# A change to a kernel

A Trainium2 kernel in raw Bass. Each change is traced through the code before it is run; then its result is given, and at the end why.

## The inputs

From the reference program:

~~~python
kernel_name = 'mk_flamingo_gated_d2_seqx_r4_679b9d'
~~~

The reference program's inputs, by name, type and shape:

~~~text
x: float32 [4, 1024, 256]
ctx_768: float32 [4, 77, 192]
g_xattn: float32 [2]
g_ffn: float32 [2]
L0_xattn_Wq: float32 [256, 256]
L0_xattn_bq: float32 [256]
L0_xattn_Wk: float32 [192, 256]
L0_xattn_bk: float32 [256]
L0_xattn_Wv: float32 [192, 256]
L0_xattn_bv: float32 [256]
L0_xattn_Wo: float32 [256, 256]
L0_xattn_bo: float32 [256]
L0_ffn_Wg: float32 [256, 8]
L0_ffn_W1: float32 [8, 256, 1024]
L0_ffn_b1: float32 [8, 1024]
L0_ffn_W2: float32 [8, 1024, 256]
L0_ffn_b2: float32 [8, 256]
L1_xattn_w_q: float32 [256, 1024]
L1_xattn_w_kv: float32 [192, 2048]
L1_xattn_w_out: float32 [1024, 256]
L1_xattn_b_out: float32 [256]
L1_ffn_W_in: float32 [256, 1024]
L1_ffn_b_in: float32 [1024]
L1_ffn_W_out: float32 [1024, 256]
L1_ffn_b_out: float32 [256]
~~~

## The kernel

This version passes the check below. Parts that the changes do not touch are left out, as marked.

~~~python
from contextlib import ExitStack
import concourse.bass as bass
from concourse import mybir
F32 = mybir.dt.float32
BF16 = mybir.dt.bfloat16
I32 = mybir.dt.int32
I16 = mybir.dt.int16
U32 = mybir.dt.uint32
ALU = mybir.AluOpType
ACT = mybir.ActivationFunctionType
AX = mybir.AxisListType.X
RMAX = bass.bass_isa.ReduceOp.max
P = 128
B, N, D = 4, 1024, 256
KEYS, DC = 77, 192
TILES = B * N // P
TPB = N // P
KD = D // P
HEADS = 16
ROWS = HEADS * KEYS
RCH = -(-ROWS // P)
CTX_K = [(0, P), (P, DC - P)]
REPS = 3
HPB = 6
SB = [(j * HPB, min(HEADS, (j + 1) * HPB)) for j in range(-(-HEADS // HPB))]
E, F, TOPK = 8, 1024, 2
# ... lines 27 to 34 stand in the diff
def wait(eng, sem, value):
    if isinstance(value, int) and value <= 0:
        return
    eng.wait_ge(sem, value)
def counted(eng, value):
    return value if isinstance(value, int) else eng.snap(eng.to_reg(value))
# ... lines 41 to 43 left out
    def sb(self, name, shape, dt=F32):
        return self.ctx.enter_context(self.nc.sbuf_tensor(f"{self.tag}_{name}", shape, dt))
# ... lines 46 to 68 left out
def prologue(nc, io, C):
    with ExitStack() as ctx:
# ... lines 71 to 102 left out
        def _(dve):
# ... lines 104 to 108 left out
            dve.wait_ge(copied, 2 * B)
# ... lines 110 to 115 left out
def attention(nc, C, x_in, x_out, w, gate_col, split, v_dram):
# ... lines 117 to 126 left out
    with ExitStack() as ctx:
# ... lines 128 to 162 left out
        ps_x, ps_q = ps_xq[:, 0:D], ps_xq[:, D:2 * D]
# ... lines 164 to 181 left out
        def has(T):
            return 0 <= T < TILES
# ... lines 184 to 236 left out
        def _(pool):
# ... lines 238 to 251 left out
            for g, mine in vgroups:
                at, part = blocks[mine[0]][0] * P - g * hpg * KEYS, vmask[:, mine[0]:mine[-1] + 1, :]
# ... lines 254 to 256 left out
            for g, mine in vgroups:
                at, part = blocks[mine[0]][0] * P - g * hpg * KEYS, vmask[:, mine[0]:mine[-1] + 1, :]
# ... lines 259 to 264 left out
            def slot(T, t, b):
# ... lines 266 to 268 left out
                if has(T):
# ... lines 270 to 273 left out
                    at, cols = T // 2, slice(u * 512, (u + 1) * 512)
# ... lines 275 to 289 left out
        def _(pe):
# ... lines 291 to 314 left out
            def slot(T, t, b):
# ... lines 316 to 356 left out
                if has(T - 2):
# ... lines 358 to 361 left out
                    for g in range(ng):
                        mine = [i for i, (c, gg) in enumerate(blocks) if gg == g]
# ... lines 364 to 380 left out
        def _(act):
# ... lines 382 to 396 left out
            def slot(T, t, b):
# ... lines 398 to 402 left out
                if has(T):
                    act.wait_ge(s["q_done"], T + 1)
                    wait(act, s["scores_done"], NSB * T)
                    for g in range(ng):
                        ins = act.activation(qT[:, g, :], ps_q[:, g * P:(g + 1) * P], ACT.Identity, bias=bq[:, g:g + 1])
# ... lines 408 to 420 left out
                if has(T - 2):
                    wait(act, s["pv_done"], T - 2)
                    for j in range(3):
                        act.wait_ge(s["turned_p"], 3 * (T - 2) + j + 1)
                        if j < 2:
                            ins = act.activation(pT[:, 4 * j:4 * j + 4, :].rearrange("p c t -> p (c t)"), ps_p[:, j, :],
                                                 ACT.Copy)
                        else:
                            last = ROWS - (RCH - 1) * P
                            act.activation(pT[:, RCH - 2, :], ps_p[:, 2, 0:P], ACT.Copy)
                            ins = act.activation(pT[0:last, RCH - 1, :], ps_p[0:last, 2, P:2 * P], ACT.Copy)
# ... lines 432 to 446 left out
        def _(dve):
# ... lines 448 to 460 left out
            def block_keys(b):
                wait(dve, s["scores_done"], NSB * TPB * (b - 1))
                if b:
                    dve.wait_ge(s["kT_done"], 1)
                    rows = kT[:, :, b, :]
                else:
                    dve.wait_ge(s["mask_step"], 5)
                    dve.wait_ge(s["k_proj"], 1)
                    rows = ps_p[:, 0, 0:ng * KEYS].rearrange("p (g k) -> p g k", g=ng)
                dve.tensor_tensor(kblk[:, b % 2, :, :].rearrange("p g (h k) -> p g h k", k=KEYS),
                                  rows.unsqueeze(2).broadcast_to((P, ng, hpg, KEYS)),
                                  kmask[:, :].unsqueeze(1).unsqueeze(3).broadcast_to((P, ng, hpg, KEYS)),
                                  ALU.mult).then_inc(s["k_done"], 1)
            def block_values(b):
# ... lines 475 to 478 left out
                for g, mine in vgroups:
                    i0, n, c0 = mine[0], len(mine), blocks[mine[0]][0]
                    ins = dve.tensor_tensor(vblk[:, b % 2, i0:i0 + n, :].rearrange("p i (h d) -> p i h d", d=dh),
                                            v_flat[:, b, c0:c0 + n, :].unsqueeze(2).broadcast_to((P, n, hpg, dh)),
                                            vmask[:, i0:i0 + n, :].unsqueeze(3).broadcast_to((P, n, hpg, dh)), ALU.mult)
                ins.then_inc(s["v_done"], 1)
            def sums(T, v):
                dve.wait_ge(s["exp_done"], T + 1)
                dve.tensor_reduce(ssum[:, :], z[:, T % NZ, :].rearrange("p (h k) -> p h k", k=KEYS), AX,
                                  ALU.add).then_inc(s["sum_done"], 1)
# ... lines 489 to 497 left out
            def slot(T, t, b):
# ... lines 499 to 511 left out
                if has(T - SKEW):
# ... lines 513 to 518 left out
                    dve.scalar_tensor_tensor(out=xo[:, v, :], in0=ps_o, scalar=C.gate[:, gate_col:gate_col + 1],
                                             in1=x[:, (t - SKEW) % RING, :], op0=ALU.mult,
                                             op1=ALU.add).then_inc(s["xo_done"], 1)
# ... lines 522 to 529 left out
                if has(T):
# ... lines 531 to 536 left out
                    for j, (h0, h1) in enumerate(SB):
                        dve.scalar_tensor_tensor(
# ... lines 539 to 541 left out
                            op0=ALU.max, op1=ALU.subtract).then_inc(s["z_done"], 1)
            run(dve, slot)
def routing(nc, C, x1_dram, xn_dram, wg, w, folded):
# ... lines 545 to 552 left out
    RING_H = PAIRS_H // 2
# ... lines 554 to 563 left out
    with ExitStack() as ctx:
# ... lines 565 to 572 left out
        vst = m.sb("vst", [P, 2, B, D])
        wg_sb = m.sb("wg", [P, KD, 32])
        stats = m.sb("stats", [P, CH, 6])
        mv = m.sb("mv", [P, TILES, 2])
        veps = m.sb("veps", [P, TILES])
        rstd = m.sb("rstd", [P, TILES])
        lT = m.sb("lT", [P, 2, P])
        lower = m.sb("lower", [P, P])
        iota_i = m.sb("iota_i", [P, P], I32)
        iota = m.sb("iota", [P, P])
        token_i = m.sb("token_i", [P, TILES], I32)
        token = m.sb("token", [P, TILES])
        rank_i = m.sb("rank_i", [P, E], I32)
        rank = m.sb("rank", [P, E])
# ... lines 587 to 600 stand in the diff
        big = [m.sb(f"big{i}", [P, TILES, E]) for i in range(2)]
        hot = m.sb("hot", [P, TOPK, TILES, E])
        both = m.sb("both", [P, TILES, E])
        run_n = [m.sb(f"run_n{i}", [P, E, TILES]) for i in range(2)]
        pad = m.sb("pad", [P, 4 * 2 * KD * P - 7 * TILES * E])
        with ExitStack() as early:
            x = Mem(nc, early, C.sems, "route").sb("x", [P, TILES, D])
# ... lines 608 to 614 stand in the diff
        ps_x = m.ps("ps_x", [P, 2, 512])
        ps_lT = m.ps("ps_lT", [P, 512])
        ps_l = m.ps("ps_l", [P, 512])
        ps_f = m.ps("ps_f", [P, NF, 512])
        ps_inv = ps_l[:, P:P + 2 * NSUB]
        ps_n = ps_x[:, 0, :].rearrange("p (a n) -> p a n", a=2)
# ... lines 621 to 625 left out
        C.rows_stored, C.row_chunks = xn_stored, NCH // 2
# ... lines 627 to 642 left out
        def _(sp):
# ... lines 644 to 679 left out
            sp.dma_start(wg_sb[:, :, 0:E], wg.rearrange("(k p) e -> p k e", p=P)).then_inc(s["wg_in"], 16)
# ... lines 681 to 714 left out
        def _(pool):
            pool.memset(lower[:, :], 1.0).then_inc(s["const_step"], 1)
            pool.iota(iota_i[:, :], pattern=[[1, P]], base=0, channel_multiplier=0).then_inc(s["const_step"], 1)
            pool.iota(token_i[:, :], pattern=[[P, TILES]], base=0, channel_multiplier=1).then_inc(s["const_step"], 1)
            pool.iota(rank_i[:, :], pattern=[[-1, E]], base=E, channel_multiplier=0).then_inc(s["const_step"], 1)
# ... lines 720 to 722 left out
            pool.tensor_copy(iota[:, :], iota_i[:, :]).then_inc(s["const_step"], 1)
# ... lines 724 to 737 left out
        def _(pe):
# ... lines 739 to 761 left out
            def project(g):
# ... lines 763 to 767 left out
                for i in range(2):
                    at = bank(proj_at[g] + i)
# ... lines 770 to 774 left out
                at = bank(proj_at[g] + 2)
                for k in range(KD):
                    rows = wq[:, u, k, :] if g < RING_H else wq_late[:, k, cols]
# ... lines 778 to 865 left out
        def _(act):
# ... lines 867 to 871 left out
            def fold_keys(g):
                for k in range(KD):
                    wait(act, k_stored[k], 16 * g)
                    for i in range(2):
                        fill = out_at[g] + 2 * k + i
                        act.wait_ge(filled, fill + 1)
                        act.activation(kst[:, k, :, i * KEYS:(i + 1) * KEYS],
                                       ps_f[:, fill % NF, 0:B * KEYS].rearrange("p (b n) -> p b n", b=B),
                                       ACT.Copy).then_inc(emptied, 1)
            def fold_values(g):
                for q in range(4):
# ... lines 883 to 886 left out
                    act.activation(vst[0:KEYS, i, 2 * pair:2 * pair + 2, :].rearrange("p b d -> p (b d)"),
                                   ps_f[0:KEYS, fill % NF, :], ACT.Copy).then_inc(emptied, 1)
            def high(i):
                act.wait_ge(s["turned"], i + 1)
                wait(act, s["lT_done"], i // 2 - 1)
                act.activation(xT[:, i % 4, :], ps_x[:, i % 2, :], ACT.Copy).then_inc(s["xT_done"], 1)
            project(0)
            for q in range(QUADS + 2):
# ... lines 895 to 897 left out
                if 1 <= q <= QUADS:
                    act.wait_ge(s["lT_done"], q)
                    wait(act, s["logits_done"], q - 2)
                    act.activation(lT[:, (q - 1) % 2, :], ps_lT[:, 0:P], ACT.Copy).then_inc(s["lT_copied"], 1)
# ... lines 902 to 939 left out
        def _(dve):
            def statistics(b):
# ... lines 942 to 950 left out
                dve.tensor_scalar(veps[:, b * CH:(b + 1) * CH], mv[:, b * CH:(b + 1) * CH, 1], EPS, None,
                                  ALU.add).then_inc(s["veps_done"], 1)
            dve.memset(wg_sb[:, :, :], 0.0).then_inc(s["wg_zero"], 1)
            statistics(0)
            for b in range(NCH):
# ... lines 956 to 958 left out
                for t in range(CH):
                    T = b * CH + t
                    dve.tensor_scalar(x[:, T, :], x[:, T, :], mv[:, T, 0:1], rstd[:, T:T + 1], ALU.subtract,
                                      ALU.mult).then_inc(s["xn_done"], 1)
            steps = [0]
            def link(ins):
                steps[0] += 1
                ins.then_inc(s["step"], 1)
                dve.wait_ge(s["step"], steps[0])
            def over(ap, n):
                return ap.unsqueeze(2).broadcast_to((P, ap.shape[1], n))
# ... lines 970 to 974 left out
            for c in range(TOPK):
                link(dve.tensor_reduce(top[:, c, :], sig[:, :, :], AX, ALU.max))
                link(dve.tensor_tensor(big[0][:, :, :], sig[:, :, :], over(top[:, c, :], E), ALU.is_equal))
                link(dve.tensor_tensor(big[1][:, :, :], big[0][:, :, :], rank_b, ALU.mult))
                link(dve.tensor_reduce(first[:, :], big[1][:, :, :], AX, ALU.max))
                link(dve.tensor_tensor(hot[:, c, :, :], rank_b, over(first[:, :], E), ALU.is_equal))
                if c == 0:
                    link(dve.scalar_tensor_tensor(out=sig[:, :, :], in0=hot[:, c, :, :], scalar=-4.0, in1=sig[:, :, :],
                                                  op0=ALU.mult, op1=ALU.add))
            link(dve.tensor_tensor(both[:, :, :], hot[:, 0, :, :], hot[:, 1, :, :], ALU.add))
            dve.wait_ge(s["step"], steps[0])
            dve.tensor_scalar(C.top[:, :, :], top[:, :, :], C.gate[:, 2:3], None, ALU.mult).then_inc(s["both_done"], 1)
            dve.wait_ge(s["counted"], 1)
            link(dve.tensor_copy(run_n[0][:, :, :], ps_n[:, 1, :].rearrange("p (t e) -> p e t", e=E)))
            cur, d = 0, 1
            while d < TILES:
                link(dve.tensor_copy(run_n[1 - cur][:, :, 0:d], run_n[cur][:, :, 0:d]))
# ... lines 992 to 1013 stand in the diff
            link(dve.tensor_copy(C.slots[:, :, :], slot_f[:, :, :]))
            link(dve.tensor_scalar(part_i[:, 0, :, :], C.slots[:, :, :], P.bit_length() - 1, None, ALU.arith_shift_right))
# ... lines 1016 to 1025 stand in the diff
                tiles = bass.ds(q * RI, RI)
                for which, n, out, done in ((0, NSUB, high_hot, "high_done"), (1, P, low_hot, "low_done")):
                    dve.tensor_tensor(out[:, v, :, :, :], iota[:, 0:n].unsqueeze(1).unsqueeze(1).broadcast_to((P, TOPK, RI, n)),
# ... lines 1029 to 1034 stand in the diff
def experts(nc, C, xn_dram, y_dram, split, b1, b2, w_in, w_out, folded):
    HB = FCH // 2
    COLS = B * KD * ROWS
    PIECES = 28
    PW = 2 * COLS // PIECES
    WROWS = ((0, 3), (3, 6), (6, 8))
    AMAX0 = 0
    COLS_IN = 2 * P
# ... lines 1043 to 1048 left out
    with ExitStack() as ctx:
# ... lines 1050 to 1054 left out
        w1_now = m.sb("w1_now", [P, 2, KD, 2, F], BF16)
        b1_now = m.sb("b1_now", [P, 2, FCH])
        xg = m.sb("xg", [P, 2, SUB, D])
        xhi = m.sb("xhi", [P, KD, SLOT_T], BF16)
        xlo = m.sb("xlo", [P, KD, SLOT_T], BF16)
        h = m.sb("h", [P, FCH, SLOT_T])
        hhi = m.sb("hhi", [P, 2, FCH, SLOT_T], BF16)
        hlo = m.sb("hlo", [P, 2, FCH, SLOT_T], BF16)
        y = m.sb("y", [P, SUB, D])
        yb = m.sb("yb", [P, SUB, D])
        job_in = m.sb("job_in", [P, 2, WIN])
        job_hi = m.sb("job_hi", [P, 2, WIN], BF16)
        job_lo = m.sb("job_lo", [P, 2, PW], BF16)
        in_scales = m.sb("in_scales", [P, F])
        amax = m.sb("amax", [P, 2, FCH])
        inv = m.sb("inv", [P, 2, FCH])
        w_scale = m.sb("w_scale", [P, 2, FCH])
# ... lines 1072 to 1077 stand in the diff
        s = {n: m.sem(n) for n in names}
        gathered = [[m.sem(f"gathered{v}_{u}") for u in range(SUB)] for v in range(2)]
        stored = [m.sem(f"stored{u}") for u in range(SUB)]
        job_loaded = [m.sem(f"job_loaded{i}") for i in range(2)]
        job_stored = [m.sem(f"job_stored{i}") for i in range(2)]
        C.slots_stored = stored
        for sem in stored:
            C.sems.remove(sem)
        block = ctx.enter_context(nc.Block())
        def run(eng, step):
            for j in range(NST + 1):
                step(j, j % 2, j // 2)
        def outputs_before(n):
# ... lines 1091 to 1097 stand in the diff
            def fold_piece(n):
                which, at = divmod((n - SPLIT0) * PW, COLS)
                return ("k", "v")[which], slice(at, at + PW)
            def load_job(n):
                if n >= 2:
# ... lines 1103 to 1122 left out
            def store_job(n):
# ... lines 1124 to 1139 left out
                elif IN0 <= n:
                    at = (n - IN0) * F // 2
                    sp.dma_start(folded["wi_q"][:, at:at + F // 2], job_hi[:, n % 2, 0:F // 2]).then_inc(job_stored[n % 2], 16)
            for u in range(SUB):
# ... lines 1144 to 1146 left out
            load_job(0)
            load_job(1)
            def step(j, v, n):
                if 1 <= j <= JOBS:
                    store_job(j - 1)
# ... lines 1152 to 1163 stand in the diff
        def _(pool):
            def step(j, v, n):
                if not has(j):
# ... lines 1167 to 1178 stand in the diff
            run(pool, step)
        @block.tensor
        def _(pe):
            def turn_x(j, v, n):
# ... lines 1183 to 1189 stand in the diff
                                          xg[:, v, u, k * P:(k + 1) * P], C.ident[:, :])
                mm.then_inc(s["turned_x"], 1)
            def turn_w(n, v):
                pe.wait_ge(job_loaded[v], 16 * (n // 2 + 1))
                for f in range(2):
                    for k in range(KD):
                        at = k * COLS_IN + f * P
                        mm = pe.transpose(ps_x[:, v, f * D + k * P:f * D + (k + 1) * P], job_in[:, v, at:at + P], C.ident[:, :])
                mm.then_inc(s["w_turned"], 1)
            def first(j, v):
                pe.wait_ge(s["w1_now_done"], j + 1)
                pe.wait_ge(s["xhi_done"], j + 1)
                pe.wait_ge(s["xlo_done"], j + 1)
                for i in range(HB):
                    wait(pe, s["gelu_done"], HB * (j - 1) + i + 1)
# ... lines 1205 to 1228 stand in the diff
            pe.wait_ge(s["bias_in"], 16)
            pe.transpose(ps_y[:, 0, 0:E * FCH], b1_rows[:, :], C.ident[0:E * FCH, 0:E * FCH]).then_inc(s["b1_turned"], 1)
            pe.wait_ge(s["b1_done"], 1)
            def step(j, v, n):
                if isinstance(j, int) and j == 0:
# ... lines 1234 to 1240 left out
                if has(j - 1):
                    second(j - 1, 1 - v, pe.value_load(C.expert[0:1, bass.ds(j - 1, 1)], min_val=0, max_val=E - 1))
            run(pe, step)
        @block.scalar
        def _(act):
            act.wait_ge(s["b1_turned"], 1)
            act.activation(b1T[:, :, :].rearrange("p e c -> p (e c)"), ps_y[:, 0, 0:E * FCH], ACT.Copy).then_inc(s["b1_done"], 1)
# ... lines 1248 to 1270 stand in the diff
                if SPLIT0 <= j < OUT0:
                    act.wait_ge(job_loaded[v], 16 * (n + 1))
                    wait(act, job_stored[v], outputs_before(j))
                    act.activation(job_hi[:, v, 0:PW], job_in[:, v, 0:PW], ACT.Copy).then_inc(s["job_high"], 1)
            run(act, step)
        @block.vector
        def _(dve):
            def weights(j, v, e):
                wait(dve, s["h_done"], HB * (j - 1))
                dve.tensor_copy(w1_now[:, v, :, :, :].rearrange("p k c f -> p (k c f)"),
                                w1s[:, bass.ds(e * KD, KD), :, :].rearrange("p k c f -> p (k c f)")).then_inc(s["w1_now_done"], 1)
                dve.wait_ge(s["b1_done"], 1)
                wait(dve, s["gelu_done"], HB * (j - 1))
                dve.tensor_copy(b1_now[:, v, :], b1T[:, bass.ds(e, 1), :].rearrange("p o f -> p (o f)")
                                ).then_inc(s["b1_now_done"], 1)
# ... lines 1286 to 1293 stand in the diff
            def link(ins):
                steps[0] += 1
                ins.then_inc(s["w_step"], 1)
                dve.wait_ge(s["w_step"], steps[0])
            def scales(i, f0, f1):
                c = slice(f0, f1)
                link(dve.tensor_scalar(amax[:, i, c], amax[:, i, c], 1e-8, None, ALU.max))
                link(dve.reciprocal(inv[:, i, c], amax[:, i, c]))
                link(dve.tensor_scalar(w_scale[:, i, c], inv[:, i, c], 127.0, None, ALU.mult))
            def integers(n, v, size):
                part = job_in[:, v, 0:size]
                link(dve.tensor_scalar(part, part, MAGIC, 127.0, ALU.subtract, ALU.min))
                wait(dve, job_stored[v], outputs_before(n))
                dve.tensor_scalar(job_hi[:, v, 0:size], part, -128.0, None, ALU.max).then_inc(s["job_done"], 1)
            def job(n, v, turn):
# ... lines 1309 to 1316 left out
                elif n < OUT0:
                    dve.wait_ge(s["job_high"], n - SPLIT0 + 1)
                    dve.tensor_tensor(job_lo[:, v, :], job_in[:, v, 0:PW], job_hi[:, v, 0:PW],
                                      ALU.subtract).then_inc(s["job_done"], 1)
                elif n < IN0:
# ... lines 1322 to 1326 left out
                    for f in range(f0, f1):
                        part = job_in[:, v, (f - f0) * D:(f - f0 + 1) * D]
                        ins = dve.tensor_scalar(part, part, w_scale[:, 1, f:f + 1], MAGIC, ALU.mult, ALU.add)
# ... lines 1330 to 1333 left out
                elif n < JOBS:
# ... lines 1335 to 1337 left out
                    at = (n - IN0) % 2 * F // 2
                    link(dve.tensor_tensor(part, part, in_scales[:, at:at + F // 2], ALU.mult))
                    link(dve.tensor_scalar(part, part, MAGIC, None, ALU.add))
                    integers(n, v, F // 2)
            def step(j, v, n):
                if isinstance(j, int) and j == 0:
                    weights(0, 0, expert(0))
                    low_x(0, 0)
                if has(j + 1):
                    weights(j + 1, 1 - v, expert(j + 1))
                if has(j):
# ... lines 1349 to 1371 stand in the diff
                job(j, v, n)
            run(dve, step)
def folded_attention(nc, C, x1_dram, y_dram, x_out, folded, bo, gate_col, b_next, gate_next, b_in):
    RING, GR, LAST, AHEAD = 8, 4, 4, 4
    NSB = len(SB)
    with ExitStack() as ctx:
# ... lines 1378 to 1382 left out
        yg = m.sb("yg", [P, GR, TOPK, D])
# ... lines 1384 to 1392 left out
        xhi = m.sb("xhi", [P, 2, KD, P], BF16)
        xlo = m.sb("xlo", [P, 2, KD, P], BF16)
# ... lines 1395 to 1403 left out
        ps_x = m.ps("ps_x", [P, 512])
# ... lines 1405 to 1408 left out
        gathered = [[m.sem(f"gathered{r}_{c}") for c in range(TOPK)] for r in range(GR)]
# ... lines 1410 to 1422 left out
        def has(T):
            return not isinstance(T, int) or 0 <= T < TILES
        @block.sync
        def _(sp):
            def load(T, r):
                sp.dma_start(x[:, r, :], x1_dram[bass.ds(T * P, P), :]).then_inc(x_loaded[r], 16)
# ... lines 1429 to 1432 left out
            def load_values(b):
                whole = (RCH - 1) * P
                for hl, name in enumerate(("vhi", "vlo")):
                    rows = folded[name].rearrange("p c -> (p c)").rearrange("(b n d) -> b n d", b=B, d=D)[b]
                    sp.dma_start(v_now[:, b % 2, hl, 0:RCH - 1, :], rows[0:whole, :].rearrange("(c p) d -> p c d", p=P)
                                 ).then_inc(v_loaded[b % 2], 16)
                    sp.dma_start(v_now[0:ROWS - whole, b % 2, hl, RCH - 1, :], rows[whole:ROWS, :]).then_inc(v_loaded[b % 2], 16)
# ... lines 1440 to 1453 left out
            def slot(T, t, b):
                if has(T - 3):
                    sp.wait_ge(s["xob_done"], T - 2)
                    sp.dma_start(x_out[bass.ds((T - 3) * P, P), :], xob[:, (t - 3) % 2, :]).then_inc(x_stored[(t - 3) % 2], 16)
# ... lines 1458 to 1464 left out
                if t == 4 and b == B - 1:
# ... lines 1466 to 1468 left out
            for i in range(2):
                sp.wait_ge(x_stored[i], 16 * TILES // 2)
        @block.gpsimd
        def _(pool):
            def power(T, u):
                pool.wait_ge(s["veps_done"], T + 1)
                pool.tensor_tensor(rstd[:, u:u + 1], veps[:, u:u + 1], C.half[:, 0:1], ALU.pow).then_inc(s["rstd_done"], 1)
            def gather(T, r, turn):
                if has(T - GR):
                    pool.wait_ge(s["x2_done"], T - GR + 1)
# ... lines 1479 to 1485 stand in the diff
            for T in range(3):
                gather(T, T, 0)
            power(0, 0)
            power(1, 1)
            pool.wait_ge(bias_in, 32)
            for i, col in enumerate((gate_col, gate_next)):
                pool.tensor_scalar(gbo[:, i, :], gbo[:, i, :], C.gate[:, col:col + 1], None, ALU.mult).then_inc(gbo_done, 1)
            pool.wait_ge(gbo_done, 2)
            def slot(T, t, b):
                if has(T - 1):
# ... lines 1496 to 1498 left out
                    pool.tensor_tensor(zt, zt, rsum[:, w, :].unsqueeze(2).broadcast_to((P, HEADS, KEYS)),
                                       ALU.mult).then_inc(s["norm_done"], 1)
                if has(T):
                    pool.wait_ge(s["xn_done"], T + 1)
                    pool.tensor_tensor(x[:, t, :], x[:, t, :], gbo[:, 0, :], ALU.add).then_inc(s["xb_done"], 1)
# ... lines 1504 to 1507 left out
                if has(T - 3):
# ... lines 1509 to 1516 left out
                    pool.tensor_tensor(xob[:, v, :], xo[:, v, :], gbo[:, 1, :], ALU.add).then_inc(s["xob_done"], 1)
            run(pool, slot)
        @block.tensor
        def _(pe):
            def turn_x(T, u):
                pe.wait_ge(s["xn_done"], T + 1)
                wait(pe, s["xlo_done"], T)
# ... lines 1524 to 1527 left out
            def slot(T, t, b):
# ... lines 1529 to 1539 left out
                if has(T):
                    if t == 0:
                        pe.wait_ge(k_loaded[b % 2], 16 * 2 * (b // 2 + 1))
                    pe.wait_ge(s["xlo_done"], T + 1)
# ... lines 1544 to 1569 left out
        def _(act):
            def high_x(T, u):
                act.wait_ge(s["turned_x"], T + 1)
                wait(act, s["scores_done"], NSB * (T - 1))
                act.activation(xhi[:, u, :, :].rearrange("p k t -> p (k t)"), ps_x[:, 0:D],
                               ACT.Copy).then_inc(s["xhi_done"], 1)
            high_x(0, 0)
            def slot(T, t, b):
                u = t % 2
                if has(T - 2):
                    wait(act, s["o_done"], T - 2)
                    for j, c0, c1, n in full:
                        if c0 < RCH - 1:
                            act.wait_ge(s["turned_p"], 3 * (T - 2) + j + 1)
                        ins = act.activation(phi[0:n, c0:c1, :].rearrange("p c t -> p (c t)"),
                                             ps_p[0:n, j, c0 % 4 * P:(c0 % 4 + c1 - c0) * P], ACT.Copy)
                        if c1 != RCH - 1:
                            ins.then_inc(s["phi_done"], 1)
                def exponentials(j):
# ... lines 1589 to 1591 left out
                    for h in range(*SB[j]):
                        ins = act.activation(z[:, u, h * KEYS:(h + 1) * KEYS],
                                             ps_sc[:, j, (h - SB[j][0]) * KEYS:(h - SB[j][0] + 1) * KEYS], ACT.Exp,
                                             bias=nmx[:, h:h + 1], accum_out=ssum[:, u, h:h + 1])
                    ins.then_inc(s["exp_done"], 1)
# ... lines 1597 to 1605 left out
        def _(dve):
# ... lines 1607 to 1642 left out
            def slot(T, t, b):
# ... lines 1644 to 1666 left out
                for bank, (h0, h1) in enumerate(SB):
                    if has(T - 2):
                        for j, c0, c1, n in full:
                            if j == bank:
                                if c0 < RCH - 1:
                                    dve.wait_ge(s["phi_done"], 3 * (T - 2) + j + 1)
                                ins = dve.tensor_tensor(plo[0:n, c0:c1, :].rearrange("p c t -> p (c t)"),
# ... lines 1674 to 1712 left out
def ffn(nc, C, x3_dram, out_dram):
    G = 4
    NG = TILES // G
    GT = G * P
    with ExitStack() as octx:
# ... lines 1718 to 1731 left out
        with ExitStack() as ctx:
# ... lines 1733 to 1741 left out
            xhi = m.sb("xhi", [P, 2, KD, GT], BF16)
            xlo = m.sb("xlo", [P, 2, KD, GT], BF16)
            ps_x = m.ps("ps_x", [P, 2, 2, 512])
            ps_h = m.ps("ps_h", [P, 4, 512])
# ... lines 1746 to 1757 left out
            def has(g):
                return not isinstance(g, int) or 0 <= g < NG
# ... lines 1760 to 1852 left out
        with ExitStack() as ctx:
# ... lines 1854 to 1856 left out
            hhi = m.sb("hhi", [P, 2, FCH, GT], BF16)
            hlo = m.sb("hlo", [P, 2, FCH, GT], BF16)
# ... lines 1859 to 1865 left out
            stored = [[m.sem(f"stored{v}_{r}") for r in range(G)] for v in range(2)]
# ... lines 1867 to 1871 left out
            def has(g):
                return 0 <= g < NG
            def group(g, f0, f1):
                return hid[:, f0:f1, g * GT:(g + 1) * GT]
            def hidden(g, f):
# ... lines 1877 to 1975 left out
def program(nc, io, out):
    x1_dram, x3_dram, xn_dram = (nc.dram_tensor(n, (B * N, D), F32).ap() for n in ("x1", "x3", "xn2"))
    y_dram = nc.dram_tensor("y_slots", (NSUB * P, D), F32).ap()
    cols = B * KD * ROWS
    folded = {n: nc.dram_tensor(f"fold_{n}", (P, cols), F32).ap() for n in ("k32", "v32")}
    folded.update({n: nc.dram_tensor(f"fold_{n}", (P, cols), BF16).ap() for n in ("khi", "klo", "vhi", "vlo")})
    folded.update({n: nc.dram_tensor(f"fold_{n}", (P, KD * F), BF16).ap() for n in ("wi_q", "wo_q")})
    folded["scales"] = nc.dram_tensor("fold_scales", (F,), F32).ap()
# ... lines 1984 to 1987 left out
        C = Consts()
        C.sems = []
        m = Mem(nc, ctx, C.sems, "all")
        C.ident = m.sb("ident", [P, P])
        C.ones = m.sb("ones", [P, P])
        C.half = m.sb("half", [P, TPB])
        C.gate = m.sb("gate", [P, 4])
        C.ctxT = m.sb("ctxT", [P, 2, B, KEYS])
        C.top = m.sb("top", [P, TOPK, TILES])
        C.slots = m.sb("slots", [P, TOPK, TILES], I32)
        C.expert = m.sb("expert", [P, NST], I32)
        C.token_of = m.sb("token_of", [P, NSUB], I32)
        C.wi_step = m.sb("wi_step", [P, FCH])
        C.wo_step = m.sb("wo_step", [P, FCH])
# ... lines 2002 to 2013 left out
        C.wi_q = m.sb("wi_q", [P, KD, F], BF16)
        C.wo_q = m.sb("wo_q", [P, FCH, D], BF16)
        C.b_in = m.sb("b_in", [P, FCH])
        C.xn4 = m.sb("xn4", [P, TILES, D])
        C.xn4_max = m.sb("xn4_max", [P, TILES])
# ... lines 2019 to 2041 left out
~~~

## The check

Each version is built for the chip and then run in the instruction-level simulator with its race detector on. The run must end, and the outputs must be finite and agree with the reference within bounds. A version can fail by a data race, a semaphore race, a deadlock, NaN or inf, wrong values, a read of memory that it has not written, or a refusal by the build. The simulator fills memory that was never written with NaN and refuses most reads of bytes that still belong to an earlier tile.

## Change 1, to the kernel above

~~~diff
--- before.py
+++ after.py
@@ -27,8 +27,10 @@
 FCH = F // P
 SLOT_T = 256
 SUB = SLOT_T // P
-NST = (B * N * TOPK + E * (SLOT_T - 1)) // SLOT_T
-NSUB = NST * SUB
+NSUB = (B * N * TOPK + E * (P - 1)) // P
+SINGLES = E + 1
+NPAIR = (NSUB - SINGLES) // SUB
+NST = NPAIR + SINGLES
 EPS = 1e-5
 CLAMP = 10000.0
 MAGIC = 1.5 * 2.0 ** 23
@@ -587,14 +589,21 @@
         sig = m.sb("sig", [P, TILES, E])
         top = m.sb("top", [P, TOPK, TILES])
         first = m.sb("first", [P, TILES])
-        tiles_f = m.sb("tiles_f", [P, E])
-        tiles_i = m.sb("tiles_i", [P, E], I32)
-        ends = [m.sb(f"ends{i}", [P, E]) for i in range(2)]
-        starts = m.sb("starts", [P, E])
+        subs_i = m.sb("subs_i", [P, E], I32)
+        tiles_i = m.sb("tiles_i", [P, 2, E], I32)
+        tiles_f = m.sb("tiles_f", [P, 2, E])
+        ends = [m.sb(f"ends{i}", [P, 2, E]) for i in range(2)]
+        starts = m.sb("starts", [P, 2, E])
+        single_at = m.sb("single_at", [P, 1])
+        single_slot = m.sb("single_slot", [P, E])
+        odd_shift = m.sb("odd_shift", [P, E])
+        edges = m.sb("edges", [P, 2, E])
+        sub_of = m.sb("sub_of", [P, NST])
+        passed = m.sb("passed", [P, 2, NST])
+        wrapped = m.sb("wrapped", [P, NST])
         slot_f = m.sb("slot_f", [P, TOPK, TILES])
         part_i = m.sb("part_i", [P, 2, TOPK, TILES], I32)
         part = m.sb("part", [P, 2, TOPK, TILES])
-        expert_f = m.sb("expert_f", [P, NST])
         tile_first = m.sb("tile_first", [P, NSUB])
         with ExitStack() as early:
             xT = Mem(nc, early, C.sems, "route").sb("xT", [P, 4, 2 * KD * P])
@@ -608,7 +617,7 @@
         wkv_late = m.sb("wkv_late", [P, 2, 2, LATE * P])
         wq_late = m.sb("wq_late", [P, KD, LATE * P])
         wo_late = m.sb("wo_late", [P, LATE, D])
-        past = m.sb("past", [P, NST, E])
+        past = m.sb("past", [P, 2, NST, E])
         low_hot = m.sb("low_hot", [P, 2, TOPK, RI, P], BF16)
         high_hot = m.sb("high_hot", [P, 2, TOPK, RI, NSUB], BF16)
         high_tok = m.sb("high_tok", [P, 2, TOPK, RI, 2, NSUB], BF16)
@@ -992,22 +1001,35 @@
                 link(dve.tensor_tensor(run_n[1 - cur][:, :, d:TILES], run_n[cur][:, :, d:TILES],
                                        run_n[cur][:, :, 0:TILES - d], ALU.add))
                 cur, d = 1 - cur, 2 * d
-            link(dve.tensor_scalar(tiles_i[:, :], run_n[cur][:, :, TILES - 1], float(SLOT_T - 1), None, ALU.add))
-            link(dve.tensor_scalar(tiles_i[:, :], tiles_i[:, :], SLOT_T.bit_length() - 1, None, ALU.arith_shift_right))
-            link(dve.tensor_copy(tiles_f[:, :], tiles_i[:, :]))
-            link(dve.tensor_copy(ends[0][:, :], tiles_f[:, :]))
+            link(dve.tensor_scalar(subs_i[:, :], run_n[cur][:, :, TILES - 1], float(P - 1), None, ALU.add))
+            link(dve.tensor_scalar(subs_i[:, :], subs_i[:, :], P.bit_length() - 1, None, ALU.arith_shift_right))
+            link(dve.tensor_scalar(tiles_i[:, 0, :], subs_i[:, :], 1, None, ALU.arith_shift_right))
+            link(dve.tensor_scalar(tiles_i[:, 1, :], subs_i[:, :], 1, None, ALU.bitwise_and))
+            link(dve.tensor_copy(tiles_f[:, :, :], tiles_i[:, :, :]))
+            link(dve.tensor_copy(ends[0][:, :, :], tiles_i[:, :, :]))
             ec, d = 0, 1
             while d < E:
-                link(dve.tensor_copy(ends[1 - ec][:, 0:d], ends[ec][:, 0:d]))
-                link(dve.tensor_tensor(ends[1 - ec][:, d:E], ends[ec][:, d:E], ends[ec][:, 0:E - d], ALU.add))
+                link(dve.tensor_copy(ends[1 - ec][:, :, 0:d], ends[ec][:, :, 0:d]))
+                link(dve.tensor_tensor(ends[1 - ec][:, :, d:E], ends[ec][:, :, d:E], ends[ec][:, :, 0:E - d], ALU.add))
                 ec, d = 1 - ec, 2 * d
-            link(dve.tensor_tensor(starts[:, :], ends[ec][:, :], tiles_f[:, :], ALU.subtract))
+            link(dve.tensor_tensor(starts[:, :, :], ends[ec][:, :, :], tiles_f[:, :, :], ALU.subtract))
+            link(dve.tensor_scalar(single_at[:, :], ends[ec][:, 0, E - 1:E], float(SUB), float(SUB * NPAIR), ALU.mult, ALU.max))
+            link(dve.tensor_scalar(single_slot[:, :], starts[:, 1, :], single_at[:, 0:1], float(P), ALU.add, ALU.mult))
+            link(dve.scalar_tensor_tensor(out=odd_shift[:, :], in0=ends[ec][:, 0, :], scalar=-float(SLOT_T), in1=single_slot[:, :],
+                                          op0=ALU.mult, op1=ALU.add))
             link(dve.tensor_tensor(run_n[1 - cur][:, :, :], run_n[cur][:, :, :],
                                    ps_n[:, 1, :].rearrange("p (t e) -> p e t", e=E), ALU.subtract))
             link(dve.tensor_tensor(big[0][:, :, :], run_n[1 - cur][:, :, :].rearrange("p e t -> p t e"),
                                    ps_n[:, 0, :].rearrange("p (t e) -> p t e", e=E), ALU.add))
-            link(dve.scalar_tensor_tensor(out=big[1][:, :, :], in0=starts[:, :].unsqueeze(1).broadcast_to((P, TILES, E)),
-                                          scalar=float(SLOT_T), in1=big[0][:, :, :], op0=ALU.mult, op1=ALU.add))
+            odd = run_n[cur][:, :, :].rearrange("p e t -> p (e t)").rearrange("p (t e) -> p t e", e=E)
+            def by_expert(ap):
+                return ap.unsqueeze(1).broadcast_to((P, TILES, E))
+            link(dve.scalar_tensor_tensor(out=odd, in0=by_expert(tiles_f[:, 0, :]), scalar=float(SLOT_T), in1=big[0][:, :, :],
+                                          op0=ALU.mult, op1=ALU.is_le))
+            link(dve.tensor_tensor(odd, odd, by_expert(odd_shift[:, :]), ALU.mult))
+            link(dve.scalar_tensor_tensor(out=big[1][:, :, :], in0=by_expert(starts[:, 0, :]), scalar=float(SLOT_T),
+                                          in1=big[0][:, :, :], op0=ALU.mult, op1=ALU.add))
+            link(dve.tensor_tensor(big[1][:, :, :], big[1][:, :, :], odd, ALU.add))
             for c in range(TOPK):
                 link(dve.tensor_tensor(big[0][:, :, :], big[1][:, :, :], hot[:, c, :, :], ALU.mult))
                 link(dve.tensor_reduce(slot_f[:, c, :], big[0][:, :, :], AX, ALU.add))
@@ -1016,10 +1038,6 @@
             link(dve.tensor_scalar(part_i[:, 1, :, :], C.slots[:, :, :], P - 1, None, ALU.bitwise_and))
             link(dve.tensor_copy(part[:, :, :, :], part_i[:, :, :, :]))
             dve.wait_ge(xn_stored[1], 16 * (NCH // 2))
-            link(dve.tensor_tensor(past[:, :, :], ends[ec][:, :].unsqueeze(1).broadcast_to((P, NST, E)),
-                                   over(iota[:, 0:NST], E), ALU.is_le))
-            link(dve.tensor_reduce(expert_f[:, :], past[:, :, :], AX, ALU.add))
-            link(dve.tensor_scalar(C.expert[:, :], expert_f[:, :], float(E - 1), None, ALU.min))
             def one_hots(q, v):
                 if not isinstance(q, int) or q >= 2:
                     dve.wait_ge(s["inv_done"], q - 1)
@@ -1029,6 +1047,18 @@
                                       part[:, which, :, tiles].unsqueeze(3).broadcast_to((P, TOPK, RI, n)),
                                       ALU.is_equal).then_inc(s[done], 1)
             run_inversion(one_hots)
+            link(dve.tensor_scalar(sub_of[:, 0:NPAIR], iota[:, 0:NPAIR], float(SUB), None, ALU.mult))
+            link(dve.tensor_scalar(sub_of[:, NPAIR:NST], iota[:, NPAIR:NST], float((SUB - 1) * NPAIR), None, ALU.add))
+            link(dve.tensor_scalar(edges[:, 0, :], ends[ec][:, 0, :], float(SUB), None, ALU.mult))
+            link(dve.tensor_scalar(edges[:, 1, :], ends[ec][:, 1, :], single_at[:, 0:1], None, ALU.add))
+            for i in range(2):
+                link(dve.tensor_tensor(past[:, i, :, :], edges[:, i, :].unsqueeze(1).broadcast_to((P, NST, E)),
+                                       over(sub_of[:, :], E), ALU.is_le))
+            link(dve.tensor_reduce(passed[:, :, :], past[:, :, :, :], AX, ALU.add))
+            link(dve.tensor_scalar(wrapped[:, :], passed[:, 0, :], float(E), -float(E), ALU.is_ge, ALU.mult))
+            link(dve.tensor_tensor(wrapped[:, :], wrapped[:, :], passed[:, 0, :], ALU.add))
+            link(dve.tensor_tensor(wrapped[:, :], wrapped[:, :], passed[:, 1, :], ALU.add))
+            link(dve.tensor_scalar(C.expert[:, :], wrapped[:, :], float(E - 1), None, ALU.min))
             dve.wait_ge(s["inv_done"], NRI)
             link(dve.tensor_scalar(tile_first[:, :], ps_inv[:, NSUB:2 * NSUB], float(P), None, ALU.mult))
             link(dve.tensor_tensor(C.token_of[:, :], ps_inv[:, 0:NSUB], tile_first[:, :], ALU.add))
@@ -1072,6 +1102,8 @@
         ps_x = m.ps("ps_x", [P, 2, 512])
         ps_h = m.ps("ps_h", [P, HB, 512])
         ps_y = m.ps("ps_y", [P, SUB, 512])
+        rows = ps_x[:, :, :].rearrange("p v (k t) -> p v k t", k=KD)
+        hidden = ps_h[:, :, :].rearrange("p i (f t) -> p i f t", f=2)
         names = ("bias_in", "b2_in", "b1_turned", "b1_done", "b1_now_done", "w1_now_done", "turned_x", "xhi_done",
                  "xlo_done", "h_done", "gelu_done", "hhi_done", "hlo_done", "y_done", "y_low", "y_sum",
                  "w_turned", "job_high", "job_done", "w_step", "scale_out", "scale_in")
@@ -1091,7 +1123,13 @@
             sizes = [0 if q < SPLIT0 else 2 if q < OUT0 else 1 for q in range(n) if q % 2 == n % 2]
             return 16 * sum(sizes)
         def has(j):
-            return not isinstance(j, int) or 0 <= j < NST
+            return 0 <= j < NST
+        def subs(j):
+            return range(SUB if j < NPAIR else 1)
+        def sub_at(j):
+            return max(0, min(j, NPAIR) * SUB + max(0, j - NPAIR))
+        def slots(j):
+            return slice(0, len(subs(j)) * P)
         @block.sync
         def _(sp):
             sp.dma_start(b1_rows[:, :], b1.rearrange("e (c f) -> (e c) f", f=P)).then_inc(s["bias_in"], 16)
@@ -1152,12 +1190,13 @@
                     if j + 1 < JOBS:
                         load_job(j + 1)
                 if has(j - 1):
-                    for u in range(SUB):
-                        sp.wait_ge(s["y_sum"], (j - 1) * SUB + u + 1)
-                        sp.dma_start(y_dram[bass.ds((j - 1) * SLOT_T + u * P, P), :], y[:, u, :]).then_inc(stored[u], 16)
+                    for u in subs(j - 1):
+                        at = sub_at(j - 1) + u
+                        sp.wait_ge(s["y_sum"], at + 1)
+                        sp.dma_start(y_dram[at * P:(at + 1) * P, :], y[:, u, :]).then_inc(stored[u], 16)
             run(sp, step)
             for u in range(SUB):
-                sp.wait_ge(stored[u], 16 * NST)
+                sp.wait_ge(stored[u], 16 * (NST, NPAIR)[u])
             for i in range(2):
                 sp.wait_ge(job_stored[i], outputs_before(JOBS + (JOBS + i) % 2))
         @block.gpsimd
@@ -1167,12 +1206,12 @@
                     return
                 if has(j - 2):
                     pool.wait_ge(s["turned_x"], j - 1)
-                    for u in range(SUB):
+                    for u in subs(j - 2):
                         pool.wait_ge(gathered[v][u], 16 * n)
-                for u in range(SUB):
+                for u in subs(j):
                     for stored_rows in C.rows_stored:
                         pool.wait_ge(stored_rows, 16 * C.row_chunks)
-                    at = C.token_of[:, j * SUB + u:j * SUB + u + 1]
+                    at = C.token_of[:, sub_at(j) + u:sub_at(j) + u + 1]
                     pool.indirect_dma_start(out=xg[:, v, u, :], out_offset=None, in_=xn_dram[:, :],
                                             in_offset=bass.IndirectOffsetOnAxis(ap=at.bitcast(U32), axis=0)
                                             ).then_inc(gathered[v][u], 16)
@@ -1183,7 +1222,7 @@
                 wait(pe, s["xlo_done"], j - 1)
                 if 2 <= j < 2 + SPLIT0:
                     pe.wait_ge(s["job_done"], j - 1)
-                for u in range(SUB):
+                for u in subs(j):
                     pe.wait_ge(gathered[v][u], 16 * (n + 1))
                     for k in range(KD):
                         mm = pe.transpose(ps_x[:, v, k * SLOT_T + u * P:k * SLOT_T + (u + 1) * P],
@@ -1205,24 +1244,24 @@
                     for f in (2 * i, 2 * i + 1):
                         parts = [(k, hl, xx) for k in range(KD) for hl, xx in ((0, xhi), (0, xlo), (1, xhi))]
                         for q, (k, hl, xx) in enumerate(parts):
-                            mm = pe.matmul(ps_h[:, i, f % 2 * SLOT_T:(f % 2 + 1) * SLOT_T],
-                                           w1_now[:, v, k, hl, f * P:(f + 1) * P], xx[:, k, :],
+                            mm = pe.matmul(hidden[:, i, f % 2, slots(j)],
+                                           w1_now[:, v, k, hl, f * P:(f + 1) * P], xx[:, k, slots(j)],
                                            start=(q == 0), stop=(q == len(parts) - 1))
                     mm.then_inc(s["h_done"], 1)
             def second(j, v, e):
-                for u in range(SUB):
-                    wait(pe, s["y_sum"], SUB * (j - 1) + u + 1)
-                    slots = slice(u * P, (u + 1) * P)
+                for u in subs(j):
+                    wait(pe, s["y_sum"], sub_at(j - 1) + u + 1 if u < len(subs(j - 1)) else 0)
+                    mine = slice(u * P, (u + 1) * P)
                     for f in range(FCH):
                         if u == 0 and f % 2 == 0:
                             pe.wait_ge(s["hhi_done"], HB * j + f // 2 + 1)
-                        pe.matmul(ps_y[:, u, :], hhi[:, v, f, slots],
+                        pe.matmul(ps_y[:, u, :], hhi[:, v, f, mine],
                                   w2s[:, bass.ds(e * FCH + f, 1), 0:2 * D].rearrange("p o f -> p (o f)"),
                                   start=(f == 0), stop=False)
                     for f in range(FCH):
                         if u == 0 and f % 2 == 0:
                             pe.wait_ge(s["hlo_done"], HB * j + f // 2 + 1)
-                        mm = pe.matmul(ps_y[:, u, 0:D], hlo[:, v, f, slots],
+                        mm = pe.matmul(ps_y[:, u, 0:D], hlo[:, v, f, mine],
                                        w2s[:, bass.ds(e * FCH + f, 1), 0:D].rearrange("p o f -> p (o f)"),
                                        start=False, stop=(f == FCH - 1))
                     mm.then_inc(s["y_done"], 1)
@@ -1248,23 +1287,22 @@
             def high_x(j, v):
                 act.wait_ge(s["turned_x"], j + 1)
                 wait(act, s["h_done"], HB * j)
-                act.activation(xhi[:, :, :].rearrange("p k t -> p (k t)"), ps_x[:, v, :], ACT.Copy).then_inc(s["xhi_done"], 1)
+                act.activation(xhi[:, :, slots(j)], rows[:, v, :, slots(j)], ACT.Copy).then_inc(s["xhi_done"], 1)
             def step(j, v, n):
                 if isinstance(j, int) and j == 0:
                     high_x(0, 0)
                 if has(j):
                     act.wait_ge(s["b1_now_done"], j + 1)
-                    wait(act, s["y_done"], SUB * (j - 1))
+                    wait(act, s["y_done"], sub_at(j - 1))
                     for i in range(HB):
                         act.wait_ge(s["h_done"], HB * j + i + 1)
                         wait(act, s["hlo_done"], HB * (j - 1) + i + 1)
                         for f in (2 * i, 2 * i + 1):
-                            ins = act.activation(h[:, f, :], ps_h[:, i, f % 2 * SLOT_T:(f % 2 + 1) * SLOT_T],
+                            ins = act.activation(h[:, f, slots(j)], hidden[:, i, f % 2, slots(j)],
                                                  ACT.Gelu_apprx_tanh, bias=b1_now[:, v, f:f + 1])
                         ins.then_inc(s["gelu_done"], 1)
                         act.wait_ge(s["gelu_done"], HB * j + i + 1)
-                        act.activation(hhi[:, v, 2 * i:2 * i + 2, :].rearrange("p f t -> p (f t)"),
-                                       h[:, 2 * i:2 * i + 2, :].rearrange("p f t -> p (f t)"),
+                        act.activation(hhi[:, v, 2 * i:2 * i + 2, slots(j)], h[:, 2 * i:2 * i + 2, slots(j)],
                                        ACT.Copy).then_inc(s["hhi_done"], 1)
                 if has(j + 1):
                     high_x(j + 1, 1 - v)
@@ -1286,8 +1324,8 @@
             def low_x(j, v):
                 dve.wait_ge(s["xhi_done"], j + 1)
                 wait(dve, s["h_done"], HB * j)
-                dve.tensor_tensor(xlo[:, :, :].rearrange("p k t -> p (k t)"), ps_x[:, v, :],
-                                  xhi[:, :, :].rearrange("p k t -> p (k t)"), ALU.subtract).then_inc(s["xlo_done"], 1)
+                dve.tensor_tensor(xlo[:, :, slots(j)], rows[:, v, :, slots(j)], xhi[:, :, slots(j)],
+                                  ALU.subtract).then_inc(s["xlo_done"], 1)
             def expert(j):
                 return dve.value_load(C.expert[0:1, bass.ds(j, 1)], min_val=0, max_val=E - 1)
             steps = [0]
@@ -1349,23 +1387,22 @@
                     for i in range(HB):
                         dve.wait_ge(s["hhi_done"], HB * j + i + 1)
                         if i == 0:
-                            wait(dve, s["y_done"], SUB * (j - 1))
-                        dve.tensor_tensor(hlo[:, v, 2 * i:2 * i + 2, :].rearrange("p f t -> p (f t)"),
-                                          h[:, 2 * i:2 * i + 2, :].rearrange("p f t -> p (f t)"),
-                                          hhi[:, v, 2 * i:2 * i + 2, :].rearrange("p f t -> p (f t)"),
-                                          ALU.subtract).then_inc(s["hlo_done"], 1)
+                            wait(dve, s["y_done"], sub_at(j - 1))
+                        dve.tensor_tensor(hlo[:, v, 2 * i:2 * i + 2, slots(j)], h[:, 2 * i:2 * i + 2, slots(j)],
+                                          hhi[:, v, 2 * i:2 * i + 2, slots(j)], ALU.subtract).then_inc(s["hlo_done"], 1)
                 if has(j + 1):
                     low_x(j + 1, 1 - v)
                 if has(j - 1):
                     e = expert(j - 1)
                     if j == 1:
                         dve.wait_ge(s["b2_in"], 16)
-                    for u in range(SUB):
-                        dve.wait_ge(s["y_done"], SUB * (j - 1) + u + 1)
+                    for u in subs(j - 1):
+                        at = sub_at(j - 1) + u
+                        dve.wait_ge(s["y_done"], at + 1)
                         dve.tensor_tensor(yb[:, u, :], ps_y[:, u, D:2 * D],
                                           b2_all[:, bass.ds(e, 1), :].rearrange("p o d -> p (o d)"),
                                           ALU.add).then_inc(s["y_low"], 1)
-                        dve.wait_ge(s["y_low"], SUB * (j - 1) + u + 1)
+                        dve.wait_ge(s["y_low"], at + 1)
                         if has(j - 2):
                             dve.wait_ge(stored[u], 16 * (j - 1))
                         dve.tensor_tensor(y[:, u, :], ps_y[:, u, 0:D], yb[:, u, :], ALU.add).then_inc(s["y_sum"], 1)
@@ -1479,7 +1516,7 @@
                     for c in range(TOPK):
                         pool.wait_ge(gathered[r][c], 16 * turn)
                 for c in range(TOPK):
-                    pool.wait_ge(C.slots_stored[c], 16 * NST)
+                    pool.wait_ge(C.slots_stored[c], 16 * (NST, NPAIR)[c])
                     pool.indirect_dma_start(out=yg[:, r, c, :], out_offset=None, in_=y_dram[:, :],
                                             in_offset=bass.IndirectOffsetOnAxis(ap=C.slots[:, c, T:T + 1].bitcast(U32), axis=0)
                                             ).then_inc(gathered[r][c], 16)
~~~

### Trace

1. The hunks, in order.
 - Constants: NSUB and NST are redefined, and SINGLES and NPAIR are added.
 - Routing tensors: subs_i, single_at, single_slot, odd_shift, edges, sub_of, passed and wrapped are added. tiles_i, tiles_f, ends and starts gain a dimension, expert_f goes, and past doubles.
 - Routing DVE: pair and single counts, prefix sums, single base, slot shift through `odd` in run_n[cur], and C.expert computed after run_inversion.
 - Experts: views `rows` and `hidden` of ps_x and ps_h, and helpers has, subs, sub_at and slots.
 - Sync, pool, PE, ACT and DVE in experts: loops and waits go from SUB*j to sub_at(j), and operands are cut to slots(j).
 - Folded attention: the wait on slots_stored uses (NST, NPAIR)[c].

2. Constants. NSUB = (8192 + 8*127)//128 = 9208//128 = 71. SINGLES = 9, NPAIR = 62//2 = 31, NST = 40. 31*2 + 9 = 71, so the layout covers NSUB exactly. The old values were NST 39 and NSUB 78. ps_inv becomes columns 128 to 269 of a 512-column bank, which fits.

3. Do all tokens get a legal slot? With S subtiles in all (S ≤ 71) and o odd experts (o ≤ 8), pairs p = (S-o)/2. If p ≤ 31, single_at = 62 and singles end by 70. If p > 31, single_at = 2p and the end is 2p + o = S ≤ 71. Both fit. The slot of an odd remainder is 256*starts0 + r + (128*(starts1+single_at) - 256*ends0) = r - 256*tiles0 + 128*(starts1+single_at), which is right. The test `tiles*256 is_le r` picks exactly those ranks.

4. Is C.expert right? sub_of is 2j for j = 0..30 and j+31 for j = 31..39, giving 62..70. Below 2p, passed[0] is under 8 and passed[1] is 0, because edges[1] ≥ single_at > sub. At or above 2p, wrapped = 8 - 8 + passed[1], the owner of the odd subtile. In a gap the value is 0, and past the last single it is clipped to 7. The values hold.

5. Is the borrowed run_n[cur] still needed when `odd` is written? Its last readers are the subs_i line and the subtraction into run_n[1 - cur]. Both are linked (increment, then a wait at that count) before `odd` is written. The chain also puts a wait between every same-engine write and read, including the pointer scalar single_at. This closes.

6. Is `past` safe over the released x bytes? `dve.wait_ge(xn_stored[1], 16 * (NCH // 2))` stays in front of its new, later position. Sizes: 39*8*4 = 1248 bytes before, 2*40*8*4 = 2560 now, while high_hot and high_tok shrink. LATE, RI and the load waits are left out, so exact placement cannot be formed. Nothing printed shows an overlap, and small tensor growth is under 1 KiB.

7. Experts helper values. subs(0..30) is two, and subs(31..39) is one. sub_at(0)=0, sub_at(1)=2, sub_at(30)=60, sub_at(31)=62, sub_at(39)=70 and sub_at(40)=71. For a negative j: sub_at(-1) = max(0, -2 + 0) = 0, and subs(-1) = range(2), because -1 < NPAIR.

8. Single tile, j = 31. turn_x writes columns k*256 + 0..127. `rows[:, v, :, slots(j)]` reads the same 128 per k, and xhi, xlo, hidden, h, hhi and hlo use the same cut. `second` reads `mine` = 0:128 only. No unwritten column is read. PSUM group starts in ps_h stay one after another inside a bank, and gelu_done still guards each bank.

9. Gathers and stores. At pool j = 33, n = 16, subs(31) is only u = 0: gathered[1][0] has had 16 gathers by tile 31, value 256 = 16*16. u = 1 is not waited on. At the end, stored[0] = 16*40 and stored[1] = 16*31, matching `(NST, NPAIR)[u]` and the consumer in folded attention. DVE's `stored[u]` wait at j-1 = 30 for u = 1 asks for 16*30, issued by tiles 0..29. These close.

10. y_done waits on ACT and DVE: `wait(..., sub_at(j - 1))`. At j = 0 this is 0 and skipped. At j = 1 it is sub_at(0) = 0. At j = 2 it is 2, which frees the hhi half of tile 0. At j = 33 it is sub_at(32) = 63, tiles 0..31. Right.

11. The remaining wait is in PE `second`: `wait(pe, s["y_sum"], sub_at(j - 1) + u + 1 if u < len(subs(j - 1)) else 0)`. What is it for the first tile? `if has(j - 1): second(j - 1, ...)` at step 1 calls second(0, ...). With j = 0 and u = 0, subs(-1) has length 2, so the condition holds and the value is sub_at(-1) + 0 + 1 = 1. The old expression gave SUB*(-1) + 0 + 1 = -1, which `wait` drops because value <= 0. The clamp in sub_at turns the dropped wait into a real `wait_ge(y_sum, 1)`.

12. Can something else raise y_sum to 1? Its only printed increment is the DVE `tensor_tensor(y[:, u, :], ps_y..., yb..., ALU.add).then_inc(s["y_sum"], 1)`. The first one is at step 1, tile 0, u = 0, behind `dve.wait_ge(s["y_done"], at + 1)` = 1. y_done is incremented by the last matmul of second's u loop, and PE reaches that only after y_sum ≥ 1. PE waits on DVE, DVE waits on PE. The omitted PE lines come before this call in the step and do not compute the y addition.

13. For later tiles the wait is sound: j = 1 asks 1 and 2, j = 31 asks sub_at(30)+1 = 61, j = 32 asks 63. The cycle is only at tile 0, but it stops everything: sync waits on y_sum ≥ 1 as well.

14. Weighing. The routing arithmetic, partial-tile slices and final counts hold. The unseen space total leaves a small doubt about the build. The cycle at second(0, ...) occurs on every schedule and for all data, ahead of any expert output. The forecast is a deadlock in the experts block, with PE on y_sum ≥ 1 and DVE on y_done ≥ 1.

Verdict before the run: it deadlocks (chance of passing: 2 in 100).

### Result

The version deadlocked.

~~~text
DeadlockException: Deadlock detected!
simulate(): machine quiescent with 5 timeline(s) still parked — deadlock:
  Core 0: PE waits for DVE, DVE waits for PE.
  The program has branches, so an instruction said to be still to come may never run.
  Core 0: PE is stuck at I-6458 (EventSemaphore, just before kernel.py:1258): exp_y_sum (Sem219) is 0 and must be >= 1. DVE I-14596 (TensorTensor, kernel.py:1408) would add 1, but comes 2 instructions after I-25648, where DVE is stuck; 70 more instructions would add to it.
  Core 0: DVE is stuck at I-25648 (FusedRegOps, just before kernel.py:1402): exp_y_done (Sem217) is 0 and must be >= 1. PE I-6545 (Matmult, kernel.py:1264) would add 1, but comes 24 instructions after I-6458, where PE is stuck; 70 more instructions would add to it.
  Core 0: PL is stuck at I-5907 (EventSemaphore, just before kernel.py:1215): exp_turned_x (Sem210) is 3 and must be >= 4. PE I-6625 (Matmult, kernel.py:1228) would add 1, but comes 95 instructions after I-6458, where PE is stuck; 36 more instructions would add to it.
  Core 0: SP is stuck at I-5521 (DMACopy, kernel.py:1196): exp_y_sum (Sem219) is 0 and must be >= 1. DVE I-14596 (TensorTensor, kernel.py:1408) would add 1, but comes 2 instructions after I-25648, where DVE is stuck; 70 more instructions would add to it.
  Core 0: ACT is stuck at I-13291 (EventSemaphore, just before kernel.py:1301): exp_y_done (Sem217) is 0 and must be >= 2. PE I-6545 (Matmult, kernel.py:1264) would add 1, but comes 24 instructions after I-6458, where PE is stuck; 70 more instructions would add to it.
~~~

## Trying a fix

Steps 11 and 12 already found this fault. The message confirms it: PE is stuck at I-6458 with exp_y_sum at 0, needing 1, and DVE at I-25648 with exp_y_done at 0, needing 1. The repair must drop tile 0's wait, which has no predecessor.

~~~diff
--- before.py
+++ after.py
@@ -1251,5 +1251,5 @@
             def second(j, v, e):
                 for u in subs(j):
-                    wait(pe, s["y_sum"], sub_at(j - 1) + u + 1 if u < len(subs(j - 1)) else 0)
+                    wait(pe, s["y_sum"], sub_at(j - 1) + u + 1 if has(j - 1) and u < len(subs(j - 1)) else 0)
                     mine = slice(u * P, (u + 1) * P)
                     for f in range(FCH):
~~~

With has(-1) false, both waits of second(0, ...) become 0 and are dropped, so PE can raise y_done and DVE can then raise y_sum. Tile 1 still waits for 1 and 2, tile 31 for 61 and tile 32 for 63, so each reuse of ps_y stays guarded. No tensor or count changes. The remaining risk is a second fault in the expert tiles, the final gathers or the numbers, which the deadlock kept from running; the printed arithmetic shows none. Chance of passing: 88 in 100.

The patched version passed the check.

The pass confirms that dropping tile 0's wait lets the experts block finish and that the outputs agree; the patched version was not run on a chip. The patch cures the fault: the call for tile 0 issues no wait on `y_sum`, as in the kernel before the change, and every later count stays as the change wrote it. It adds no order and gives up no part of the change. The other calls of `sub_at(j - 1)` with j = 0 yield 0, which `wait` drops.

## Why change 1 failed

The rule comes from the code: `wait` returns when `value <= 0`. Before the change, `SUB * (j - 1) + u + 1` gave -1 and 0 for tile 0, so no wait was issued, and that alone protected the first call.

A chip would hang too (not run): neither semaphore could leave 0, and the Trainium skill's page on debugging hangs lists unsatisfiable semaphore waits as a cause.

The trace in hindsight. Steps 11 and 12 decided it, and both hold. Step 6 left the placement of `past` open, and step 12 leaned on left-out PE lines. The failing run got past the build and into the experts block, which closes the doubt about the build in step 14. The pass of the patched version shows that the check finds no fault in the routing arithmetic, partial-tile slices or final counts, nor in the placement of `past`.

To carry over. When a linear wait count is replaced by a clamped helper, evaluate it at the index before the first tile: a value of 0 or less that the wait helper used to drop may become a real wait on an increment that depends on the waiter.
